# Two-layer graph attention: per-chunk split of mask units between ACT and DVE, an earlier start of chunk 0, reordered layer-1 sign groups, and a finer adjacency check with five buffers

A Trainium2 kernel in raw Bass, reviewed for correctness before it was run.

## The reference

~~~python
import numpy as np
import jax
import jax.numpy as jnp
def _softmax(x, axis=-1):
    return jax.nn.softmax(x, axis=axis)
def _gelu(x):
    return jax.nn.gelu(x, approximate=True)
def _silu(x):
    return jax.nn.silu(x)
def _sigmoid(x):
    return jax.nn.sigmoid(x)
def _layernorm(x, axis=-1, eps=1e-05):
    m = jnp.mean(x, axis=axis, keepdims=True)
    v = jnp.var(x, axis=axis, keepdims=True)
    return (x - m) / jnp.sqrt(v + eps)
def _scatter_add(tgt, idx, src, axis=0):
    return tgt.at[idx].add(src)
def _segment_sum(src, seg, n):
    return jax.ops.segment_sum(src, seg, n)
kernel_name = 'mk_adj_resnorm_d2_adj_r2_dfec11'
def setup_inputs(seed: int=0):
    np.random.seed(seed)
    _w = jnp.asarray
    def _rec_inputs():
        import jax
        import jax.numpy as jnp
        _gk = jax.random.key(seed)
        x = -0.000929 + 1 * jax.random.normal(jax.random.fold_in(_gk, 1), (4096, 128), jnp.float32)
        _a = jax.random.bernoulli(jax.random.fold_in(_gk, 2), 0.000976562, (4096, 4096))
        _a = jnp.logical_or(_a, jnp.swapaxes(_a, -1, -2))
        _a = jnp.logical_or(_a, jnp.eye(4096, dtype=bool))
        adj = _a.astype(jnp.int32)
        return (x, adj)
    x, adj = _rec_inputs()
    def _L0_gnn_setup():
        import jax, jax.numpy as jnp
        import numpy as np
        NEG_INF = -9000000000000000.0
        ALPHA = 0.2
        key = jax.random.key(seed)
        k1, k2, k3, k4 = jax.random.split(key, 4)
        N, F_IN, H, D = (4096, 128, 4, 32)
        h = jax.random.normal(k1, (N, F_IN), dtype=jnp.float32)
        adj = jax.random.randint(k2, (N, N), 0, 2, dtype=jnp.int32)
        W = jax.random.normal(k3, (F_IN, H * D), dtype=jnp.float32) * (1.0 / np.sqrt(F_IN))
        a = jax.random.normal(k4, (1, H, 2 * D), dtype=jnp.float32)
        return {'h': h, 'adj': adj, 'W': W, 'a': a}
    _L0_gnn_all = _L0_gnn_setup()
    _L0_gnn_in = {k: v for k, v in _L0_gnn_all.items() if k in ('W', 'a')}
    del _L0_gnn_all
    def _L1_gnn_setup():
        import jax, jax.numpy as jnp
        import numpy as np
        EPS = 1e-07
        MAX_NORM = 1.0 - 0.001
        ALPHA = 0.2
        NEG_INF = -9000000000000000.0
        def _proj(x, max_norm=MAX_NORM):
            norm = jnp.clip(jnp.linalg.norm(x, axis=-1, keepdims=True), EPS)
            return jnp.where(norm > max_norm, x / norm * max_norm, x)
        def _logmap0(x):
            norm = jnp.clip(jnp.linalg.norm(x, axis=-1, keepdims=True), EPS, 1.0 - EPS)
            return jnp.arctanh(norm) * x / norm
        def _expmap0(v):
            norm = jnp.clip(jnp.linalg.norm(v, axis=-1, keepdims=True), EPS)
            return jnp.tanh(norm) * v / norm
        key = jax.random.key(seed)
        k1, k2, k3 = jax.random.split(key, 3)
        N, D = (6144, 128)
        x = jax.random.normal(k1, (N, D), dtype=jnp.float32) * 0.01
        adj = jax.random.randint(k2, (N, N), 0, 2, dtype=jnp.int32)
        a = jax.random.normal(k3, (2 * D, 1), dtype=jnp.float32) * 0.2
        a = _proj(a, 0.9)
        return {'x': x, 'adj': adj, 'a': a}
    _L1_gnn_all = _L1_gnn_setup()
    _L1_gnn_in = {k: v for k, v in _L1_gnn_all.items() if k in ('a',)}
    del _L1_gnn_all
    return {'x': x, 'adj': adj, 'L0_gnn_W': _L0_gnn_in['W'], 'L0_gnn_a': _L0_gnn_in['a'], 'L1_gnn_a': _L1_gnn_in['a']}
def reference(x, adj, L0_gnn_W, L0_gnn_a, L1_gnn_a):
    import jax
    import jax.numpy as jnp
    def _L0_gnn_ref(h, adj, W, a):
        import jax, jax.numpy as jnp
        import numpy as np
        NEG_INF = -9000000000000000.0
        ALPHA = 0.2
        N = h.shape[0]
        H = a.shape[1]
        D = a.shape[2] // 2
        Wh = (h @ W).reshape(N, H, D)
        a_src = a[0, :, :D]
        a_dst = a[0, :, D:]
        s_src = jnp.einsum('nhd,hd->nh', Wh, a_src)
        s_dst = jnp.einsum('nhd,hd->nh', Wh, a_dst)
        e = s_src[:, None, :] + s_dst[None, :, :]
        e = jnp.where(e >= 0, e, ALPHA * e)
        e = jnp.where(adj[:, :, None] > 0, e, NEG_INF)
        attention = jax.nn.softmax(e, axis=1)
        h_prime = jnp.einsum('ijh,jhd->ihd', attention, Wh)
        return jax.nn.elu(h_prime.reshape(N, H * D))
    def _L1_gnn_ref(x, adj, a):
        import jax, jax.numpy as jnp
        import numpy as np
        EPS = 1e-07
        MAX_NORM = 1.0 - 0.001
        ALPHA = 0.2
        NEG_INF = -9000000000000000.0
        def _proj(x, max_norm=MAX_NORM):
            norm = jnp.clip(jnp.linalg.norm(x, axis=-1, keepdims=True), EPS)
            return jnp.where(norm > max_norm, x / norm * max_norm, x)
        def _logmap0(x):
            norm = jnp.clip(jnp.linalg.norm(x, axis=-1, keepdims=True), EPS, 1.0 - EPS)
            return jnp.arctanh(norm) * x / norm
        def _expmap0(v):
            norm = jnp.clip(jnp.linalg.norm(v, axis=-1, keepdims=True), EPS)
            return jnp.tanh(norm) * v / norm
        D = a.shape[0] // 2
        x_tan = _logmap0(x)
        wh1 = x_tan @ a[:D]
        wh2 = x_tan @ a[D:]
        e = jax.nn.leaky_relu(wh1 + wh2.T, ALPHA)
        scores = jnp.where(adj > 0, e, NEG_INF)
        attention = jax.nn.softmax(scores, axis=1)
        x_tan_prime = attention @ x_tan
        return _proj(_expmap0(x_tan_prime))
    x = _layernorm(x + _L0_gnn_ref(x, adj, L0_gnn_W, L0_gnn_a), axis=-1)
    x = _layernorm(x + _L1_gnn_ref(x, adj, L1_gnn_a), axis=-1)
    return x
_drawn_inputs = setup_inputs
def setup_inputs(seed=0):
    import zlib
    import numpy as np
    out = dict(_drawn_inputs(seed))
    spreads = {}
    factors = {}
    for name, (base, spread) in spreads.items():
        noise = np.random.default_rng([zlib.crc32(name.encode()), seed]).standard_normal(out[name].shape)
        drawn = base * np.exp(spread * noise) if base else spread * noise
        out[name] = jnp.asarray(drawn.astype(out[name].dtype))
    for name, factor in factors.items():
        out[name] = (out[name] * factor).astype(out[name].dtype)
    return out
~~~

## The kernel before

This version passed the check below.

Parts that the change does not touch are left out, as marked.

~~~python
import concourse.bass as bass
from concourse import mybir
from contextlib import ExitStack
F32, BF16, FP8, I32, U8, U16 = (mybir.dt.float32, mybir.dt.bfloat16, mybir.dt.float8e4, mybir.dt.int32, mybir.dt.uint8,
                                mybir.dt.uint16)
ALU = mybir.AluOpType
ACT = mybir.ActivationFunctionType
AXX = mybir.AxisListType.X
P = 128
SLOPE = 0.2
NEG_INF = 9.0e15
EPS = 1e-7
MAX_NORM = 1.0 - 0.001
LN_EPS = 1e-5
BANK = 512
PARTS = 3
TWO = 0x40
BOTH_SIGNS = float(0x8080)
LARGEST_SCORE = (40.0, 75.0)
LEAST_SCORE = (40.0, 100.0)
LARGEST_VARIANCE = 1e30
class Chain:
# ... lines 23 to 41 left out
def two_layer_gat(nc, x, adj, W, a0, a1, out):
    N, F = x.shape
    H, D = a0.shape[1], a0.shape[2] // 2
    T = N // P
    PAIRS = N // (2 * P)
# ... lines 47 to 50 left out
    def paired(ap):
        return ap.rearrange("p (q r) f -> p q (r f)", r=2)
    CT = 8
    C = CT * P
    NC = T // CT
    JU = 4
    UH = T // JU
    U = H * UH
    NB = CT // 2
    SLOTS, ABOVE_SLOTS = 6, 2
    K0 = D + 1
    K1 = F + 1
    W0 = 2 * PARTS * K0
    ON_ACT = [who == "A" for who in H // 2 * ("AVAVAAVA" "AVAAVAAA")]
    NA, ND = sum(ON_ACT), U - sum(ON_ACT)
    DIRECT = [how == "D" for how in H * "DD-D----"]
    GQ = 8
    QT = PAIRS // GQ
    Q = CT * QT
    QUARTERS = 4
    AHEAD = 4
    LAG = 4
    TAKE_AT = 1
    PIECES_AT = [3, 4, 5, 6, 11, 13]
    def groups_at(c, u):
        first, last = (12, 27) if c == 0 else (6, 27)
        if not first <= u <= last or c + 1 == NC:
            return range(0)
        n, k = last - first + 1, u - first
        return range(k * Q // n, (k + 1) * Q // n)
    RT = 4
    R = RT * P
    NR = T // RT
    GT = 8
    NG = T // GT
    HALF = GT // 2
    W1 = 2 * PARTS * K1
    CHECKS = 64
    CHECK = N * N // P // CHECKS
    EARLY = T - CT
    score_rows = nc.dram_tensor("score_rows", (2 * H, N), F32, kind="Internal").ap()
    score_rows1 = nc.dram_tensor("score_rows1", (1, N), F32, kind="Internal").ap()
    general_rows1 = nc.dram_tensor("general_rows1", (1, N), F32, kind="Internal").ap()
    values_kept = nc.dram_tensor("values_kept", (P, T, F), F32, kind="Internal").ap()
    masks_kept = nc.dram_tensor("masks_kept", (NC, P, PAIRS, C // 2), I32, kind="Internal").ap()
    ctx = ExitStack()
    with ctx:
        def sb(name, shape, dt=F32, where=ctx):
            return where.enter_context(nc.sbuf_tensor(name, shape, dt))
        def sem(name):
            return ctx.enter_context(nc.semaphore(name))
        def sems(*names):
            return [sem(n) for n in names]
        ident = sb("ident", [P, P])
# ... lines 105 to 110 left out
        bank = [ctx.enter_context(nc.psum_tensor(f"bank{i}", [P, BANK], F32)) for i in range(8)]
# ... lines 112 to 159 left out
        taken_at = [0]
        def of_ring(*shape):
            size = 1
            for n in shape:
# ... lines 164 to 167 left out
            return ring_f[:, lo:lo + size]
        late_sides = [of_ring(GT, K1).rearrange("p (t k) -> p t k", k=K1) for _ in range(2)]
        early_f = masks[:, 0, T * R + GT * R:2 * T * R].bitcast(F32)
        early_sides = [early_f[:, n * GT * K1:(n + 1) * GT * K1].rearrange("p (t k) -> p t k", k=K1) for n in range(2)]
        evac1 = of_ring(RT, 2, K1).rearrange("p (t b k) -> p t b k", b=2, k=K1)
        mixed1 = of_ring(RT, K1).rearrange("p (t k) -> p t k", k=K1)
        inverse1 = of_ring(RT)
        attended1 = of_ring(RT, F).rearrange("p (t f) -> p t f", f=F)
        fast_close = dict(
            work=of_ring(RT, F).rearrange("p (t f) -> p t f", f=F),
            result=of_ring(2, RT, F).rearrange("p (y t f) -> p y t f", y=2, f=F),
            small=of_ring(8, RT).rearrange("p (k t) -> p k t", t=RT),
            stats=of_ring(RT, 6).rearrange("p (t k) -> p t k", k=6),
            mean_var=of_ring(RT, 2).rearrange("p (t k) -> p t k", k=2))
        check_in = [of_ring(CHECK).bitcast(I32),
                    moving_flat[:, (NG - 1) * GT * W1:(NG - 1) * GT * W1 + 2 * CHECK].bitcast(I32)]
        check_out = [s_rows[:, 1, :].bitcast(FP8)[:, n * CHECK:(n + 1) * CHECK] for n in range(2)]
        s_rows1 = s_rows[:, 0, :].rearrange("p (y i) -> p y i", y=2)
        sides_of_run = [[masks[:, y, b * T * R:(b + 1) * T * R] for b in range(2)] for y in range(2)]
        def j_tile(half, k):
            return half.rearrange("p (q i r) -> p q i r", i=C, r=2)[:, k // 2, :, k % 2]
        def j_tile1(half, j):
            return half.rearrange("p (q i r) -> p q i r", i=R, r=2)[:, j // 2, :, j % 2]
        XPARTS = 4
        x_in = sems(*(f"x_in{k}" for k in range(XPARTS)))
        small_in, ident_zero, ident_ready, ones_ready, ident_b_ready = sems(
            "small_in", "ident_zero", "ident_ready", "ones_ready", "ident_b_ready")
        a_spread, dve_steps, proj_ready, weights_ready, transposed, T_copied, projected, taken = sems(
            "a_spread", "dve_steps", "proj_ready", "weights_ready", "transposed", "T_copied", "projected", "taken")
        s_spread, s_first, scores_turned, scores_copied, exp_given, scores_out, values_out = sems(
            "s_spread", "s_first", "scores_turned", "scores_copied", "exp_given", "scores_out", "values_out")
        cast_asked, cast_given, side_done, a1_taken, turned, turned_out, kept = sems(
            "cast_asked", "cast_given", "side_done", "a1_taken", "turned", "turned_out", "kept")
        quarter_in = sems("quarter_in0", "quarter_in1")
        adj_in = sems(*(f"adj_in{k}" for k in range(AHEAD)))
        s_in = sems("s_head_in0", "s_head_in1")
        s_read_act, s_read_dve = sems("s_read_act", "s_read_dve")
        signs_ready, compared, below_ready, unit_ready, unit_done, acc_ready, acc_taken = sems(
            "signs_ready", "compared", "below_ready", "unit_ready", "unit_done", "acc_ready", "acc_taken")
        elu_asked, elu_given = sems("elu_asked", "elu_given")
        roots_asked, roots_given, logs_asked, logs_given, scores1_ready, factors_asked, exp1_given, scores1_out = sems(
            "roots_asked", "roots_given", "logs_asked", "logs_given", "scores1_ready", "factors_asked", "exp1_given",
            "scores1_out")
        cast1_asked, cast1_given, moving1_ready = sems("cast1_asked", "cast1_given", "moving1_ready")
        mask_in = sems("mask_in0", "mask_in1")
        s_run_in = sems("s_run_in0", "s_run_in1")
        signs1_ready, compared1, below1_ready, group_ready, tile_ready, pair_taken = sems(
            "signs1_ready", "compared1", "below1_ready", "group_ready", "tile_ready", "pair_taken")
        check_loaded = sems("check_loaded0", "check_loaded1")
        minus_ready, check_done, odd_ready, odd_in, flag_ready = sems(
            "minus_ready", "check_done", "odd_ready", "odd_in", "flag_ready")
        turn_bank = [bank[4 + i] for i in range(4)]
        class Closing:
            def __init__(self, name, work, result, small, stats, mean_var, inv_std):
                self.work, self.result, self.small, self.stats, self.mean_var = work, result, small, stats, mean_var
                self.inv_std = inv_std
                self.asked, self.given, self.ready = sems(f"{name}_asked", f"{name}_given", f"{name}_ready")
                self.stored = sems(f"{name}_stored0", f"{name}_stored1")
            def dve(self, step, v, e):
                dve, y = step.engine, e % 2
# ... lines 228 to 279 left out
            def all_stored(self, sp):
                for y in range(2):
                    sp.wait_ge(self.stored[y], 16 * (NR // 2))
        def roots_ask(step, rows, lo, hi, asked):
            dve = step.engine
# ... lines 285 to 341 left out
        fast_closing = Closing("close", inv_std=inv_std, **fast_close)
        def load_quarter(pool, k):
            for q in range(NB):
                pool.dma_start(quarter[:, k % 2, :].rearrange("p (q r n) -> p q r n", r=2, n=C)[:, q, :, :],
                               adj_blocks[:, q, :, k * C:(k + 1) * C]).then_inc(quarter_in[k % 2], 16)
        def load_adj(pool, c, t):
            pool.dma_start(adj_tiles[:, t % AHEAD, :], adj_blocks[:, c * (CT // 2) + t // 2, t % 2, :])\
                .then_inc(adj_in[t % AHEAD], 16)
# ... lines 350 to 356 left out
                dst = turn_bank[n % 4][:, :].bitcast(BF16)
                for b in range(4):
                    for r in range(2):
                        last = pe.transpose(dst[:, (2 * b + r) * P:(2 * b + r + 1) * P],
                                            src[:, 2 * m + r, b * P:(b + 1) * P], ident_b[:, :])
                last.then_inc(turned, 1)
        def take_quarter(act, k):
            for m in range(CT // 2):
                n = k * (CT // 2) + m
                act.wait_ge(turned, n + 1)
                dst = masks[:, 0, :].bitcast(U16).rearrange("p (j i) -> p j i", i=C)
                act.activation(dst[:, 4 * k:4 * k + 4, 2 * m * P:(2 * m + 2) * P],
                               turn_bank[n % 4][:, :].bitcast(U16).rearrange("p (j i) -> p j i", i=2 * P),
                               ACT.Copy, bias=BOTH_SIGNS, scale=float(TWO)).then_inc(turned_out, 1)
        def turn_group(pe, c, q):
            t = q // QT
# ... lines 373 to 381 left out
        def take_group(act, c, q):
# ... lines 383 to 385 left out
            act.activation(dst[:, j:j + GQ, t * P:(t + 1) * P],
                           turn_bank[q % 4][:, :].bitcast(U16).rearrange("p (j i) -> p j i", i=P),
                           ACT.Copy, bias=BOTH_SIGNS, scale=float(TWO)).then_inc(turned_out, 1)
        def weigh_values(dve, h):
            for b in range(2):
# ... lines 391 to 404 left out
                dve.tensor_tensor(all_columns[:, :, h, b, 2, :], parts0[b], all_columns[:, :, h, b, 1, :], ALU.subtract)\
                    .then_inc(side_done, 1)
        def round_part(act, h, q):
            for b in range(2):
                act.wait_ge(cast_asked, 4 * h + 2 * q + b + 1)
                act.activation(all_columns[:, :, h, b, q, :], parts0[b], ACT.Copy).then_inc(cast_given, 1)
        def act_count(u):
            return sum(ON_ACT[:u])
        def direct_count(u):
            return sum(DIRECT[:u])
        def below_slot(c, u):
            return ring[:, (c * U + u) % SLOTS, :]
        def above_count(c, u):
            return c * (U - sum(DIRECT)) + u - direct_count(u)
        def above_slot(c, u):
            return ring[:, SLOTS + above_count(c, u) % ABOVE_SLOTS, :]
        by_above = [c * U + u for c in range(NC) for u in range(U) if not DIRECT[u]]
        def wait_slot(engine, c, u):
            n = c * U + u - SLOTS
            if n >= 0:
                engine.wait_ge(unit_done, n + 1)
        def wait_above_slot(dve, c, u):
            n = above_count(c, u) - ABOVE_SLOTS
            if n >= 0:
                dve.wait_ge(unit_done, by_above[n] + 1)
        def wait_s(engine, c, u):
            h = u // UH
            if c == 0 and h < 2:
                engine.wait_ge(s_first, 2 * (h + 1))
            else:
                engine.wait_ge(s_in[h % 2], c * 32 + 16 * (h // 2))
        def act_unit(act, c, u):
            h, g = divmod(u, UH)
            if g == 0:
                wait_s(act, c, u)
            if not ON_ACT[u]:
                return
            wait_slot(act, c, u)
            below = below_slot(c, u)
            for k in range(JU):
                last = act.activation(j_tile(below, k), s_rows[:, h % 2, :], ACT.Sign,
                                      bias=scores[:, g * JU + k, h:h + 1], saturate=False)
            last.then_inc(signs_ready, 1)
            if g == UH - 1:
                act.wait_ge(signs_ready, c * NA + act_count(u + 1))
                act.sem_inc(s_read_act, 1)
        def dve_compare(dve, c, u):
            h, g = divmod(u, UH)
            wait_slot(dve, c, u)
            below = below_slot(c, u).bitcast(U8)
            for k in range(JU):
                j = g * JU + k
                last = dve.tensor_scalar(j_tile(below, k), s_rows[:, h % 2, :], neg_d[:, h, j:j + 1],
                                         float(TWO), ALU.is_lt, ALU.mult)
            last.then_inc(compared, 1)
        def dve_unit(dve, c, u):
            h, g = divmod(u, UH)
            if g == 0:
                wait_s(dve, c, u)
            if g + 1 < UH and not ON_ACT[u + 1]:
                dve_compare(dve, c, u + 1)
            below = below_slot(c, u).bitcast(I32)
            m = masks[:, c % 2, :].bitcast(I32)[:, g * (JU * C // 4):(g + 1) * (JU * C // 4)]
            done = unit_ready if DIRECT[u] else below_ready
            if c == 0 and h == 0 and g % 2 == 0:
                dve.wait_ge(turned_out, (g // 2 + 1) * (Q // QUARTERS))
            elif c > 0 and u == 0:
                dve.wait_ge(turned_out, (c + 1) * Q)
            if ON_ACT[u]:
                dve.wait_ge(signs_ready, c * NA + act_count(u + 1))
                dve.scalar_tensor_tensor(out=below, in0=below, scalar=1, in1=m, op0=ALU.logical_shift_right,
                                         op1=ALU.bitwise_and).then_inc(done, 1)
            else:
                dve.wait_ge(compared, c * ND + (u + 1 - act_count(u + 1)))
                dve.tensor_tensor(below, below, m, ALU.bitwise_and).then_inc(done, 1)
                if all(ON_ACT[u + 1:(h + 1) * UH]):
                    dve.sem_inc(s_read_dve, 1)
            if not DIRECT[u]:
                dve.wait_ge(below_ready, c * (U - sum(DIRECT)) + (u + 1 - direct_count(u + 1)))
                wait_above_slot(dve, c, u)
                dve.tensor_tensor(above_slot(c, u).bitcast(I32), m, below, ALU.bitwise_xor).then_inc(unit_ready, 1)
        def pe_unit(pe, c, u):
            h, g = divmod(u, UH)
            if c == 0 and g == 0:
                pe.wait_ge(side_done, 2 * (h + 1))
            pe.wait_ge(unit_ready, c * U + (u + 1))
            below = below_slot(c, u)
            for t in range(CT):
                b, at = t // 2, (t % 2) * W0
                if g == 0 and t % 2 == 0 and (c > 0 or h > 0):
                    pe.wait_ge(acc_taken, c * (H * NB) + ((h - 1) * NB + b + 1))
                for k in range(JU):
                    j = g * JU + k
                    mine = slice(t * P, (t + 1) * P)
                    of_below = j_tile(below, k)[:, mine]
                    if DIRECT[u]:
                        of_all = j_tile(masks[:, c % 2, :], j)[:, mine]
                        weighed = ((of_all, 0, PARTS * K0), (of_below, 0, W0))
                    else:
                        weighed = ((j_tile(above_slot(c, u), k)[:, mine], 0, PARTS * K0), (of_below, PARTS * K0, W0))
                    for mask, lo, hi in weighed:
                        first = j == 0 and t % 2 == 0 and mask is weighed[0][0]
                        last = pe.matmul(bank[b][:, at + lo:at + hi], mask, moving[:, j, h, lo:hi],
                                         start=first, stop=(j == T - 1), skip_group_check=True)
                if g == UH - 1 and t % 2 == 1:
                    last.then_inc(acc_ready, 1)
                elif t == CT - 1:
                    last.then_inc(unit_done, 1)
            if g == UH - 1:
                pe.wait_ge(acc_ready, c * (H * NB) + (h + 1) * NB)
                pe.sem_inc(unit_done, 1)
# ... lines 516 to 559 left out
        def round_part1(act, g, q):
            sides = early_sides if g == 0 else late_sides
            for b in range(2):
                act.wait_ge(cast1_asked, 4 * g + 2 * q + b + 1)
                act.activation(moving_part(g, b, q), sides[b], ACT.Copy).then_inc(cast1_given, 1)
        def signs(act, e, g):
            y = e % 2
            if g == 0:
# ... lines 568 to 570 left out
                elif e == 1:
                    act.wait_ge(unit_done, NC * U)
            for k in range(GT if e == 0 else HALF):
                j = g * GT + k
# ... lines 575 to 577 left out
        def split_group(dve, e, g):
# ... lines 579 to 585 left out
            if e > 0:
# ... lines 587 to 590 left out
                last.then_inc(compared1, 1)
            dve.wait_ge(signs1_ready, e * NG + (g + 1))
            mine, here = words(below, g * GT, on_act), words(above, g * GT, on_act)
            dve.scalar_tensor_tensor(out=mine, in0=mine, scalar=1, in1=here, op0=ALU.logical_shift_right,
                                     op1=ALU.bitwise_and).then_inc(below1_ready, 1)
            if e > 0:
                dve.wait_ge(compared1, (e - 1) * NG + (g + 1))
                mine, here = words(below, g * GT + HALF, HALF), words(above, g * GT + HALF, HALF)
                dve.tensor_tensor(mine, mine, here, ALU.bitwise_and).then_inc(below1_ready, 1)
            dve.wait_ge(below1_ready, g + 1 if e == 0 else NG + 2 * ((e - 1) * NG + g + 1))
            dve.tensor_tensor(words(above, g * GT, GT), words(above, g * GT, GT), words(below, g * GT, GT),
                              ALU.bitwise_xor).then_inc(group_ready, 1)
        def take_run(step, e):
# ... lines 604 to 611 left out
            mine = slice(e * RT, (e + 1) * RT)
            dve.wait_ge(exp1_given, 4 if e < EARLY // RT else 8)
            flat = evac1.rearrange("p t b k -> p (t b) k")
            step(dve.tensor_tensor(flat, flat, over(factors1[:, mine, :].rearrange("p t b -> p (t b)"), 2 * RT, K1), ALU.mult))
            step(dve.tensor_tensor(mixed1, evac1[:, :, 1, :], evac1[:, :, 0, :], ALU.subtract))
            step(dve.reciprocal(inverse1, mixed1[:, :, F]))
            step(dve.tensor_tensor(attended1, mixed1[:, :, 0:F], over(inverse1, RT, F), ALU.mult))
            fast_closing.dve(step, attended1, e)
        def check_part(act, k):
            act.wait_ge(check_loaded[k % 2], 16 * (k // 2 + 1))
            if k >= 2:
                act.wait_ge(check_done, k - 1)
            act.activation(check_out[k % 2], check_in[k % 2], ACT.Square, bias=minus_one[:, 0:1], scale=2.0,
                           accum_out=checks[:, k:k + 1], saturate=False).then_inc(check_done, 1)
        def late_scores(sp, n):
            lo, hi = (0, EARLY) if n == 0 else (EARLY, T)
            sp.wait_ge(scores1_ready, n + 1)
            sp.dma_start(score_rows1[0:1, lo * P:hi * P].rearrange("o (t p) -> p (o t)", p=P), s1[:, lo:hi],
                         allow_slow_non_contiguous=True)\
                .then_inc(scores1_out, 16)
        def load_masks(sp, e):
            per = C // R
            words = slice((e % per) * R // 2, (e % per + 1) * R // 2)
            sp.dma_start(sides_of_run[e % 2][0].bitcast(I32).rearrange("p (q i) -> p q i", i=R // 2),
                         masks_kept[e // per, :, :, words]).then_inc(mask_in[e % 2], 16)
        def load_s1(sp, e):
            sp.dma_start(s_rows1[:, e % 2, :], score_rows1[0:1, e * R:(e + 1) * R].broadcast_to([P, R]))\
                .then_inc(s_run_in[e % 2], 16)
        def late_exp(act, n):
            lo, hi = (0, EARLY) if n == 0 else (EARLY, T)
            act.wait_ge(scores1_ready, n + 1)
            act.activation(above_d1[:, lo:hi], d1[:, lo:hi], ACT.Exp).then_inc(exp1_given, 1)
            act.activation(below_d1[:, lo:hi], d1[:, lo:hi], ACT.Exp, scale=SLOPE).then_inc(exp1_given, 1)
            act.wait_ge(factors_asked, n + 1)
            act.activation(factors1[:, lo:hi, 0], rows[:, 0, lo:hi], ACT.Exp, scale=1.0 - SLOPE).then_inc(exp1_given, 1)
            act.activation(factors1[:, lo:hi, 1], rows[:, 1, lo:hi], ACT.Exp, scale=SLOPE - 1.0).then_inc(exp1_given, 1)
        def raise_flag(step):
            dve = step.engine
            dve.wait_ge(check_done, CHECKS)
            dve.wait_ge(exp1_given, 8)
            flat = scores[:, :, :].rearrange("p t k -> p (t k)")
# ... lines 653 to 673 left out
        with nc.Block() as block:
            @block.sync
            def _(sp):
# ... lines 677 to 683 left out
                sp.wait_ge(scores_copied, 1)
                sp.dma_start(score_rows.rearrange("k (t p) -> t k p", p=P), turned_scores).then_inc(scores_out, 16)
                sp.wait_ge(taken, T // 2)
                sp.dma_start(values_kept, values).then_inc(values_out, 16)
                sp.wait_ge(scores_out, 16)
                def keep(c):
                    sp.wait_ge(turned_out, (c + 1) * Q)
# ... lines 691 to 698 left out
                for c in range(NC):
# ... lines 700 to 704 left out
                    if c + 1 < NC:
                        load_s(c + 1, 0)
                sp.wait_ge(kept, 16 * NC)
                sp.wait_ge(unit_done, (NC - 1) * U)
                load_masks(sp, 0)
                late_scores(sp, 0)
                sp.wait_ge(scores1_out, 16)
                sp.wait_ge(s_read_act, (NC - 1) * H + 3)
                sp.wait_ge(s_read_dve, (NC - 1) * H + 3)
                load_s1(sp, 0)
                load_s1(sp, 1)
                sp.wait_ge(unit_done, NC * U)
                load_masks(sp, 1)
                late_scores(sp, 1)
# ... lines 719 to 730 left out
            def _(pool):
                pool.memset(ones, 1.0).then_inc(ones_ready, 1)
                pool.memset(ident[:, :], 0.0).then_inc(ident_zero, 1)
                pool.wait_ge(ident_zero, 1)
                pool.affine_select(out=ident[:, :], in_=ident[:, :], compare_op=ALU.not_equal, fill=1.0, base=0,
                                   pattern=[[-1, P]], channel_multiplier=1).then_inc(ident_ready, 1)
                pool.wait_ge(ident_ready, 1)
                pool.tensor_copy(ident_b[:, :], ident[:, :]).then_inc(ident_b_ready, 1)
                pool.memset(minus_one[:, :], -1.0).then_inc(minus_ready, 1)
                pool.wait_ge(x_in[XPARTS - 2], 16)
                load_quarter(pool, 0)
                pool.wait_ge(x_in[XPARTS - 1], 16)
                load_quarter(pool, 1)
                for k in range(2, QUARTERS):
                    pool.wait_ge(turned, (k - 1) * (Q // QUARTERS))
                    load_quarter(pool, k)
                for c in range(1, NC):
                    for t in range(CT):
                        if c == 1 and t < AHEAD:
                            pool.wait_ge(turned, (QUARTERS - 1 + t // 2) * (Q // QUARTERS))
                        else:
                            pool.wait_ge(turned, c * Q + (t - AHEAD + 1) * QT)
                        load_adj(pool, c, t)
                pool.wait_ge(unit_done, NC * U)
                for k in range(CHECKS):
                    if k >= 2:
                        pool.wait_ge(check_done, k - 1)
                    pool.dma_start(check_in[k % 2], adj_flat[:, k * CHECK:(k + 1) * CHECK]).then_inc(check_loaded[k % 2], 16)
            @block.tensor
            def _(pe):
                pe.wait_ge(small_in, 48)
                pe.wait_ge(ones_ready, 1)
                pe.matmul(bank[2][:, 0:2 * F], ones[0:1, :], a_row, start=True, stop=True)
                pe.matmul(bank[3][:, 0:2 * F], ones[0:1, :], a1_row, start=True, stop=True).then_inc(a_spread, 1)
# ... lines 765 to 801 left out
                last.then_inc(scores_turned, 1)
                pe.wait_ge(s_first, 4)
                turn_quarter(pe, 0)
                pe.wait_ge(scores_copied, 1)
                for c in range(NC):
                    for u in range(U):
                        if c == 0 and u in (1, 3, 5):
                            turn_quarter(pe, u // 2 + 1)
                        for q in groups_at(c, u):
                            turn_group(pe, c + 1, q)
                        pe_unit(pe, c, u)
                for e in range(NR):
                    if e == 0:
                        pe.wait_ge(acc_taken, NC * H * NB)
                        for j in range(T):
                            if j % GT == 0:
                                pe.wait_ge(group_ready, j // GT + 1)
                                pe.wait_ge(moving1_ready, 2 * (j // GT + 1))
                            for t in range(RT):
                                for side in range(2):
# ... lines 822 to 828 left out
                    for t in range(RT):
                        pe.wait_ge(pair_taken, (e - 1) * RT + (t + 1))
                        for j in range(T):
                            if t == 0 and j % GT == 0:
                                pe.wait_ge(group_ready, e * NG + (j // GT + 1))
                            for side in range(2):
                                last = pe.matmul(bank[2 * t + side][:, 0:PARTS * K1],
# ... lines 836 to 840 left out
            def _(act):
# ... lines 842 to 852 left out
                act.activation(above_d[:, :, :], by_head(0), ACT.Exp).then_inc(exp_given, 1)
                act.activation(below_d[:, :, :], by_head(0), ACT.Exp, scale=SLOPE).then_inc(exp_given, 1)
                act.activation(lift[:, :, :], by_head(H), ACT.Exp, scale=1.0 - SLOPE).then_inc(exp_given, 1)
                act.wait_ge(scores_turned, 1)
                for k in range(2):
                    last = act.activation(turned_scores[:, 4 * k:4 * k + 4, :].rearrange("t k p -> t (k p)"),
                                          bank[k][0:T, :], ACT.Copy)
                last.then_inc(scores_copied, 1)
                round_part(act, 0, 0)
                take_quarter(act, 0)
                round_part(act, 0, 1)
                for c in range(NC):
                    for u in range(U):
                        act_unit(act, c, u)
                        for q in groups_at(c, u - LAG):
                            if q == 0 and c == 0:
                                act.wait_ge(side_done, 2 * H)
                                act.wait_ge(values_out, 16)
                            elif q == 0:
                                act.wait_ge(unit_done, c * U)
                                act.wait_ge(kept, c * 16)
                            take_group(act, c + 1, q)
                        if c == 0:
                            if u in (1, 3, 5):
                                round_part(act, u // 2 + 1, 0)
                            if u in (2, 4, 6):
                                round_part(act, u // 2, 1)
                                if u == 4:
                                    act.wait_ge(scores_out, 16)
                                take_quarter(act, u // 2)
                        if c > 0 and u == 4:
                            elu_exp(act, c - 1)
                        if c == NC - 1:
                            if u == 18:
                                act.wait_ge(roots_asked, 1)
                                act.activation(rows[:, 2:4, 0:EARLY], rows[:, 0:2, 0:EARLY], ACT.Sqrt).then_inc(roots_given, 1)
# ... lines 889 to 892 left out
                                late_exp(act, 0)
                            if u == 27:
                                round_part1(act, 0, 0)
                            if u == 29:
                                round_part1(act, 0, 1)
                signs(act, 0, 0)
                round_part1(act, 1, 0)
                round_part1(act, 1, 1)
                signs(act, 0, 1)
                elu_exp(act, NC - 1)
                round_part1(act, 2, 0)
                round_part1(act, 2, 1)
                signs(act, 0, 2)
                act.wait_ge(roots_asked, 2)
                act.activation(rows[:, 2:4, EARLY:T], rows[:, 0:2, EARLY:T], ACT.Sqrt).then_inc(roots_given, 1)
                act.wait_ge(logs_asked, 2)
                act.activation(rows[:, 8:10, EARLY:T], rows[:, 8:10, EARLY:T], ACT.Ln).then_inc(logs_given, 1)
                late_exp(act, 1)
                round_part1(act, 3, 0)
                round_part1(act, 3, 1)
                signs(act, 0, 3)
                for g in range(NG):
                    signs(act, 1, g)
                act.wait_ge(minus_ready, 1)
                done = 0
                for e in range(NR):
                    fast_closing.act(act, e)
                    for g in range(NG):
                        if e + 2 < NR:
                            signs(act, e + 2, g)
                        while done < min(CHECKS, CHECKS * (e * NG + g + 1) // (NG * (NR - 2))):
                            check_part(act, done)
                            done += 1
            @block.vector
            def _(dve):
                step = Chain(dve, dve_steps)
                dve.wait_ge(a_spread, 1)
                w_heads = proj[:, 0:F].rearrange("p (h d) -> p h d", h=H)
                a_heads = bank[2][:, 0:2 * F].rearrange("p (h k d) -> p h k d", h=H, k=2)
# ... lines 932 to 943 left out
                    dve.tensor_copy(values[:, 2 * n:2 * n + 2, :], two[:, :, 0:F])
                    dve.tensor_copy(scores[:, 2 * n:2 * n + 2, :], two[:, :, F:F + 2 * H]).then_inc(taken, 1)
                dve.wait_ge(taken, T // 2)
                step(dve.tensor_scalar(neg_d[:, :, :].rearrange("p h t -> p t h"), scores[:, :, 0:H], -1.0, None, ALU.mult))
                weigh_values(dve, 0)
                take_high(dve, 0)
                take_middle(dve, 0)
                def close_piece(c, n):
                    if n == 0:
                        dve.wait_ge(elu_given, c + 1)
                        summed_at[0] = hidden_sum(step, attended, work, c)
                    elif n == 1:
                        step.need(summed_at[0])
                        summed_at[0] = moments(step, work, stats)
                    elif n == 2:
                        step.need(summed_at[0])
                        summed_at[0] = centre(step, work, stats, mean_var, c)
                    else:
                        step.need(summed_at[0])
                        summed_at[0] = dot(step, work, c, n - 3)
# ... lines 964 to 974 left out
                for c in range(NC):
                    for u in range(U):
# ... lines 977 to 990 left out
                        if c == NC - 1:
# ... lines 992 to 1001 left out
                            if u == 23:
                                dve.wait_ge(kept, 16 * (NC - 1))
                                dve.wait_ge(unit_done, (NC - 1) * U)
                                weigh_group(dve, 0)
                            if u == 26:
# ... lines 1007 to 1010 left out
                take_head(step, NC - 1, H - 1)
                dve.wait_ge(unit_done, NC * U)
                weigh_group(dve, 1)
                take_high1(dve, 1)
# ... lines 1015 to 1065 left out
        B = N // BANK
# ... lines 1067 to 1072 left out
        class General:
# ... lines 1074 to 1090 left out
            def wait_loaded(self, engine):
                engine.wait_ge(self.loaded, 32 if self.heads > 1 else 16)
            def dve(self, dve):
                heads, width = self.heads, self.width
# ... lines 1095 to 1169 left out
        with nc.Block() as block:
# ... lines 1171 to 1184 left out
            def _(dve):
                with flagged(dve):
# ... lines 1187 to 1189 left out
                    for c in range(NC):
                        source = summed[:, c * CT:(c + 1) * CT, :]
                        dve.tensor_scalar(g_work, source, 0.0, None, ALU.min).then_inc(g_elu_asked, 1)
                        dve.wait_ge(g_elu_given, c + 1)
                        step.need(hidden_sum(step, source, g_work, c))
# ... lines 1195 to 1230 left out
_INS = ['x', 'adj', 'L0_gnn_W', 'L0_gnn_a', 'L1_gnn_a']
_OUTS = [((4096, 128), 'float32')]
def kernel(**inputs):
# ... lines 1234 to 1239 left out
    for name in _INS:
        a = _np.ascontiguousarray(inputs[name])
        arrays[f"in_{name}_dram"] = a
        args.append(nc.dram_tensor(f"in_{name}_dram", a.shape, _mybir.dt.from_np(a.dtype), kind="ExternalInput").ap())
    for i, (shape, dtype) in enumerate(_OUTS):
        dt = _mybir.dt.from_np(_np.dtype(dtype))
        args.append(nc.dram_tensor(f"out_{i}_dram", shape, dt, kind="ExternalOutput").ap())
# ... lines 1247 to 1250 left out
~~~

## The change

The change balances the engines chunk by chunk: `ON_ACT` and `DIRECT` become tables over all `NC * U` units, and every count of increments becomes cumulative. Chunk 0 starts sooner, because DVE compares unit 0 itself while ACT interleaves quarter evacuation with rounding, and PE turns each quarter one unit earlier. At the layer boundary ACT issues its sign groups ahead of the rounding casts, so that DVE can split run 0 without waiting. The adjacency check moves to 128 smaller pieces, with five load buffers and four output buffers, run after the signs of each run.

~~~diff
--- before.py
+++ after.py
@@ -60,11 +60,18 @@
     SLOTS, ABOVE_SLOTS = 6, 2
     K0 = D + 1
     K1 = F + 1
     W0 = 2 * PARTS * K0
-    ON_ACT = [who == "A" for who in H // 2 * ("AVAVAAVA" "AVAAVAAA")]
-    NA, ND = sum(ON_ACT), U - sum(ON_ACT)
-    DIRECT = [how == "D" for how in H * "DD-D----"]
+    ON_ACT = [who == "A" for who in
+              "VAVAAVAA" "AVAVAAVA" "AVAVAAVA" "AVAVAAVA"
+              "AVAVAAVA" "AVAAVAAA" "AVAVAAVA" "AVAAVAAA"
+              "AVAVAAVA" "AVAAVAAA" "AVAVAAVA" "AVAAVAAA"
+              "AVAAVAAA" "AVAAVAAA" "AVAAVAAA" "AAAAVAAA"]
+    DIRECT = [how == "D" for how in
+              "DDDDDDDD" "DD-D----" "DD-D----" "DD-D----"
+              "DD-D----" "DD------" "DD-D----" "DD------"
+              "DD-D----" "DD------" "DD-D----" "DD------"
+              "DD-DD-D-" "DD-DD-D-" "DD-DD-D-" "DD-D-D--"]
     GQ = 8
     QT = PAIRS // GQ
     Q = CT * QT
     QUARTERS = 4
@@ -84,9 +91,9 @@
     GT = 8
     NG = T // GT
     HALF = GT // 2
     W1 = 2 * PARTS * K1
-    CHECKS = 64
+    CHECKS = 128
     CHECK = N * N // P // CHECKS
     EARLY = T - CT
     score_rows = nc.dram_tensor("score_rows", (2 * H, N), F32, kind="Internal").ap()
     score_rows1 = nc.dram_tensor("score_rows1", (1, N), F32, kind="Internal").ap()
@@ -178,11 +185,13 @@
             result=of_ring(2, RT, F).rearrange("p (y t f) -> p y t f", y=2, f=F),
             small=of_ring(8, RT).rearrange("p (k t) -> p k t", t=RT),
             stats=of_ring(RT, 6).rearrange("p (t k) -> p t k", k=6),
             mean_var=of_ring(RT, 2).rearrange("p (t k) -> p t k", k=2))
-        check_in = [of_ring(CHECK).bitcast(I32),
-                    moving_flat[:, (NG - 1) * GT * W1:(NG - 1) * GT * W1 + 2 * CHECK].bitcast(I32)]
-        check_out = [s_rows[:, 1, :].bitcast(FP8)[:, n * CHECK:(n + 1) * CHECK] for n in range(2)]
+        free = (NG - 1) * GT * W1
+        check_in = [of_ring(CHECK).bitcast(I32) for _ in range(2)] + \
+            [moving_flat[:, free + n * 2 * CHECK:free + (n + 1) * 2 * CHECK].bitcast(I32) for n in range(3)]
+        CB = len(check_in)
+        check_out = [s_rows[:, 1, :].bitcast(FP8)[:, n * CHECK:(n + 1) * CHECK] for n in range(4)]
         s_rows1 = s_rows[:, 0, :].rearrange("p (y i) -> p y i", y=2)
         sides_of_run = [[masks[:, y, b * T * R:(b + 1) * T * R] for b in range(2)] for y in range(2)]
         def j_tile(half, k):
             return half.rearrange("p (q i r) -> p q i r", i=C, r=2)[:, k // 2, :, k % 2]
@@ -212,9 +221,9 @@
         mask_in = sems("mask_in0", "mask_in1")
         s_run_in = sems("s_run_in0", "s_run_in1")
         signs1_ready, compared1, below1_ready, group_ready, tile_ready, pair_taken = sems(
             "signs1_ready", "compared1", "below1_ready", "group_ready", "tile_ready", "pair_taken")
-        check_loaded = sems("check_loaded0", "check_loaded1")
+        check_loaded = sems(*(f"check_loaded{n}" for n in range(CB)))
         minus_ready, check_done, odd_ready, odd_in, flag_ready = sems(
             "minus_ready", "check_done", "odd_ready", "odd_in", "flag_ready")
         turn_bank = [bank[4 + i] for i in range(4)]
         class Closing:
@@ -359,10 +368,10 @@
                     for r in range(2):
                         last = pe.transpose(dst[:, (2 * b + r) * P:(2 * b + r + 1) * P],
                                             src[:, 2 * m + r, b * P:(b + 1) * P], ident_b[:, :])
                 last.then_inc(turned, 1)
-        def take_quarter(act, k):
-            for m in range(CT // 2):
+        def take_quarter(act, k, some=range(CT // 2)):
+            for m in some:
                 n = k * (CT // 2) + m
                 act.wait_ge(turned, n + 1)
                 dst = masks[:, 0, :].bitcast(U16).rearrange("p (j i) -> p j i", i=C)
                 act.activation(dst[:, 4 * k:4 * k + 4, 2 * m * P:(2 * m + 2) * P],
@@ -407,19 +416,19 @@
         def round_part(act, h, q):
             for b in range(2):
                 act.wait_ge(cast_asked, 4 * h + 2 * q + b + 1)
                 act.activation(all_columns[:, :, h, b, q, :], parts0[b], ACT.Copy).then_inc(cast_given, 1)
-        def act_count(u):
-            return sum(ON_ACT[:u])
-        def direct_count(u):
-            return sum(DIRECT[:u])
+        def act_count(c, u):
+            return sum(ON_ACT[:c * U + u])
+        def dve_count(c, u):
+            return c * U + u - act_count(c, u)
         def below_slot(c, u):
             return ring[:, (c * U + u) % SLOTS, :]
         def above_count(c, u):
-            return c * (U - sum(DIRECT)) + u - direct_count(u)
+            return c * U + u - sum(DIRECT[:c * U + u])
         def above_slot(c, u):
             return ring[:, SLOTS + above_count(c, u) % ABOVE_SLOTS, :]
-        by_above = [c * U + u for c in range(NC) for u in range(U) if not DIRECT[u]]
+        by_above = [n for n in range(NC * U) if not DIRECT[n]]
         def wait_slot(engine, c, u):
             n = c * U + u - SLOTS
             if n >= 0:
                 engine.wait_ge(unit_done, n + 1)
@@ -436,18 +445,18 @@
         def act_unit(act, c, u):
             h, g = divmod(u, UH)
             if g == 0:
                 wait_s(act, c, u)
-            if not ON_ACT[u]:
+            if not ON_ACT[c * U + u]:
                 return
             wait_slot(act, c, u)
             below = below_slot(c, u)
             for k in range(JU):
                 last = act.activation(j_tile(below, k), s_rows[:, h % 2, :], ACT.Sign,
                                       bias=scores[:, g * JU + k, h:h + 1], saturate=False)
             last.then_inc(signs_ready, 1)
             if g == UH - 1:
-                act.wait_ge(signs_ready, c * NA + act_count(u + 1))
+                act.wait_ge(signs_ready, act_count(c, u + 1))
                 act.sem_inc(s_read_act, 1)
         def dve_compare(dve, c, u):
             h, g = divmod(u, UH)
             wait_slot(dve, c, u)
@@ -460,28 +469,28 @@
         def dve_unit(dve, c, u):
             h, g = divmod(u, UH)
             if g == 0:
                 wait_s(dve, c, u)
-            if g + 1 < UH and not ON_ACT[u + 1]:
+            if g + 1 < UH and not ON_ACT[c * U + u + 1]:
                 dve_compare(dve, c, u + 1)
             below = below_slot(c, u).bitcast(I32)
             m = masks[:, c % 2, :].bitcast(I32)[:, g * (JU * C // 4):(g + 1) * (JU * C // 4)]
-            done = unit_ready if DIRECT[u] else below_ready
+            done = unit_ready if DIRECT[c * U + u] else below_ready
             if c == 0 and h == 0 and g % 2 == 0:
                 dve.wait_ge(turned_out, (g // 2 + 1) * (Q // QUARTERS))
             elif c > 0 and u == 0:
                 dve.wait_ge(turned_out, (c + 1) * Q)
-            if ON_ACT[u]:
-                dve.wait_ge(signs_ready, c * NA + act_count(u + 1))
+            if ON_ACT[c * U + u]:
+                dve.wait_ge(signs_ready, act_count(c, u + 1))
                 dve.scalar_tensor_tensor(out=below, in0=below, scalar=1, in1=m, op0=ALU.logical_shift_right,
                                          op1=ALU.bitwise_and).then_inc(done, 1)
             else:
-                dve.wait_ge(compared, c * ND + (u + 1 - act_count(u + 1)))
+                dve.wait_ge(compared, dve_count(c, u + 1))
                 dve.tensor_tensor(below, below, m, ALU.bitwise_and).then_inc(done, 1)
-                if all(ON_ACT[u + 1:(h + 1) * UH]):
+                if all(ON_ACT[c * U + u + 1:c * U + (h + 1) * UH]):
                     dve.sem_inc(s_read_dve, 1)
-            if not DIRECT[u]:
-                dve.wait_ge(below_ready, c * (U - sum(DIRECT)) + (u + 1 - direct_count(u + 1)))
+            if not DIRECT[c * U + u]:
+                dve.wait_ge(below_ready, above_count(c, u + 1))
                 wait_above_slot(dve, c, u)
                 dve.tensor_tensor(above_slot(c, u).bitcast(I32), m, below, ALU.bitwise_xor).then_inc(unit_ready, 1)
         def pe_unit(pe, c, u):
             h, g = divmod(u, UH)
@@ -496,9 +505,9 @@
                 for k in range(JU):
                     j = g * JU + k
                     mine = slice(t * P, (t + 1) * P)
                     of_below = j_tile(below, k)[:, mine]
-                    if DIRECT[u]:
+                    if DIRECT[c * U + u]:
                         of_all = j_tile(masks[:, c % 2, :], j)[:, mine]
                         weighed = ((of_all, 0, PARTS * K0), (of_below, 0, W0))
                     else:
                         weighed = ((j_tile(above_slot(c, u), k)[:, mine], 0, PARTS * K0), (of_below, PARTS * K0, W0))
@@ -617,12 +626,12 @@
             step(dve.reciprocal(inverse1, mixed1[:, :, F]))
             step(dve.tensor_tensor(attended1, mixed1[:, :, 0:F], over(inverse1, RT, F), ALU.mult))
             fast_closing.dve(step, attended1, e)
         def check_part(act, k):
-            act.wait_ge(check_loaded[k % 2], 16 * (k // 2 + 1))
-            if k >= 2:
-                act.wait_ge(check_done, k - 1)
-            act.activation(check_out[k % 2], check_in[k % 2], ACT.Square, bias=minus_one[:, 0:1], scale=2.0,
+            act.wait_ge(check_loaded[k % CB], 16 * (k // CB + 1))
+            if k >= 4:
+                act.wait_ge(check_done, k - 3)
+            act.activation(check_out[k % 4], check_in[k % CB], ACT.Square, bias=minus_one[:, 0:1], scale=2.0,
                            accum_out=checks[:, k:k + 1], saturate=False).then_inc(check_done, 1)
         def late_scores(sp, n):
             lo, hi = (0, EARLY) if n == 0 else (EARLY, T)
             sp.wait_ge(scores1_ready, n + 1)
@@ -752,11 +761,11 @@
                             pool.wait_ge(turned, c * Q + (t - AHEAD + 1) * QT)
                         load_adj(pool, c, t)
                 pool.wait_ge(unit_done, NC * U)
                 for k in range(CHECKS):
-                    if k >= 2:
-                        pool.wait_ge(check_done, k - 1)
-                    pool.dma_start(check_in[k % 2], adj_flat[:, k * CHECK:(k + 1) * CHECK]).then_inc(check_loaded[k % 2], 16)
+                    if k >= CB:
+                        pool.wait_ge(check_done, k - CB + 1)
+                    pool.dma_start(check_in[k % CB], adj_flat[:, k * CHECK:(k + 1) * CHECK]).then_inc(check_loaded[k % CB], 16)
             @block.tensor
             def _(pe):
                 pe.wait_ge(small_in, 48)
                 pe.wait_ge(ones_ready, 1)
@@ -804,9 +813,9 @@
                 turn_quarter(pe, 0)
                 pe.wait_ge(scores_copied, 1)
                 for c in range(NC):
                     for u in range(U):
-                        if c == 0 and u in (1, 3, 5):
+                        if c == 0 and u in (0, 2, 4):
                             turn_quarter(pe, u // 2 + 1)
                         for q in groups_at(c, u):
                             turn_group(pe, c + 1, q)
                         pe_unit(pe, c, u)
@@ -858,13 +867,18 @@
                     last = act.activation(turned_scores[:, 4 * k:4 * k + 4, :].rearrange("t k p -> t (k p)"),
                                           bank[k][0:T, :], ACT.Copy)
                 last.then_inc(scores_copied, 1)
                 round_part(act, 0, 0)
-                take_quarter(act, 0)
+                take_quarter(act, 0, range(2))
                 round_part(act, 0, 1)
+                take_quarter(act, 0, range(2, 4))
+                act_unit(act, 0, 0)
+                act_unit(act, 0, 1)
+                take_quarter(act, 1)
                 for c in range(NC):
                     for u in range(U):
-                        act_unit(act, c, u)
+                        if c > 0 or u > 1:
+                            act_unit(act, c, u)
                         for q in groups_at(c, u - LAG):
                             if q == 0 and c == 0:
                                 act.wait_ge(side_done, 2 * H)
                                 act.wait_ge(values_out, 16)
@@ -876,11 +890,13 @@
                             if u in (1, 3, 5):
                                 round_part(act, u // 2 + 1, 0)
                             if u in (2, 4, 6):
                                 round_part(act, u // 2, 1)
-                                if u == 4:
-                                    act.wait_ge(scores_out, 16)
-                                take_quarter(act, u // 2)
+                            if u == 2:
+                                act.wait_ge(scores_out, 16)
+                                take_quarter(act, 2)
+                            if u == 4:
+                                take_quarter(act, 3)
                         if c > 0 and u == 4:
                             elu_exp(act, c - 1)
                         if c == NC - 1:
                             if u == 18:
@@ -895,35 +911,35 @@
                                 round_part1(act, 0, 0)
                             if u == 29:
                                 round_part1(act, 0, 1)
                 signs(act, 0, 0)
+                signs(act, 0, 1)
                 round_part1(act, 1, 0)
                 round_part1(act, 1, 1)
-                signs(act, 0, 1)
                 elu_exp(act, NC - 1)
+                signs(act, 0, 2)
                 round_part1(act, 2, 0)
                 round_part1(act, 2, 1)
-                signs(act, 0, 2)
                 act.wait_ge(roots_asked, 2)
                 act.activation(rows[:, 2:4, EARLY:T], rows[:, 0:2, EARLY:T], ACT.Sqrt).then_inc(roots_given, 1)
                 act.wait_ge(logs_asked, 2)
                 act.activation(rows[:, 8:10, EARLY:T], rows[:, 8:10, EARLY:T], ACT.Ln).then_inc(logs_given, 1)
                 late_exp(act, 1)
                 round_part1(act, 3, 0)
+                signs(act, 0, 3)
                 round_part1(act, 3, 1)
-                signs(act, 0, 3)
                 for g in range(NG):
                     signs(act, 1, g)
                 act.wait_ge(minus_ready, 1)
                 done = 0
                 for e in range(NR):
                     fast_closing.act(act, e)
-                    for g in range(NG):
-                        if e + 2 < NR:
+                    if e + 2 < NR:
+                        for g in range(NG):
                             signs(act, e + 2, g)
-                        while done < min(CHECKS, CHECKS * (e * NG + g + 1) // (NG * (NR - 2))):
-                            check_part(act, done)
-                            done += 1
+                    while done < min(CHECKS, CHECKS * (e + 1) // (NR - 1)):
+                        check_part(act, done)
+                        done += 1
             @block.vector
             def _(dve):
                 step = Chain(dve, dve_steps)
                 dve.wait_ge(a_spread, 1)
@@ -946,8 +962,10 @@
                 dve.wait_ge(taken, T // 2)
                 step(dve.tensor_scalar(neg_d[:, :, :].rearrange("p h t -> p t h"), scores[:, :, 0:H], -1.0, None, ALU.mult))
                 weigh_values(dve, 0)
                 take_high(dve, 0)
+                wait_s(dve, 0, 0)
+                dve_compare(dve, 0, 0)
                 take_middle(dve, 0)
                 def close_piece(c, n):
                     if n == 0:
                         dve.wait_ge(elu_given, c + 1)
~~~

## The check

The check is the build for the chip, then a run in the instruction-level simulator with its race detector on. The run must end, and the outputs must be finite and agree with the reference within bounds. The ways it can end:

A. it passes
B. a data race: two accesses to the same memory (SBUF, PSUM or DRAM) that nothing orders, a PSUM bank conflict among them
C. a semaphore race: a wait that different increments can meet, or an increment or clear that is not ordered with a wait and can change what the wait sees
D. deadlock or hang: instructions wait on each other for ever, whether the build finds the cycle, the simulator stops, or the run times out
E. NaN or inf turns up in an output or on the way
F. wrong values: finite, but they differ from the reference by more than the check allows
G. a read of memory that was never written or still holds another tile's data, or an access out of bounds
H. the build refuses the kernel: no space, an operand or instruction that the hardware rules do not allow, or a check of the builder such as low-precision accumulation
I. the chip stops the program with an error

## The review, before the run

Constants: T=32, NC=4, U=32, C=1024, R=512, GT=8, NG=4, K1=129, W1=774, CHECK=1024, CB=5.

**Unit tables.**
- Both tables hold 128 letters.
- Only unit (0,0) opens a head with V, and `dve_compare(dve, 0, 0)` covers it. Every head ends in A and holds at least one V, so `s_read_act` and `s_read_dve` still rise once per head.
- `act_count`, `dve_count` and `above_count(c, u + 1)` are prefix sums matching the order of increments. `by_above` matches `above_slot`.
- Every head opens with D at j=0, and in either branch `start` still falls on the first matmul of each bank, since `first` asks only for j=0, an even t and the first mask.
- The extra DIRECT units read `masks[:, c % 2, :]`. Chunk c+1 fills the other half, and later overwrites of chunk 3's half wait on `unit_done`.

**Chunk 0 start.**
- `turned_out` still rises in the order n=0..15.
- PE turns quarter 1 at u=0, which needs ACT's quarter 0. That needs `round_part(act, 0, 1)`, hence `take_high(dve, 0)`, which precedes the new compare. No cycle.
- - Quarters 2 and 3 at PE u=2 and u=4 need units 0–1 and 2–3: ACT has already issued the signs of units 1 and 3, and DVE compares units 0 and 2 itself.
- The `scores_out` wait still precedes `take_quarter(act, 2)`.

**Check buffers.**
- The two ring pieces total the old 2048 words.
- The `moving_flat` pieces span 18576 to 24720, and layer 0 needs 32·4·198 = 25344 elements.
- Four outputs of 1024 bytes fill the 4096-byte `s_rows[:, 1, :]`.
- Reuse waits `k - 3` for outputs and `k - CB + 1` for loads are exact, with one DMA in flight per semaphore.
- All 128 checks now end at e=6 instead of e=5. This would deadlock only if `raise_flag` precedes `take_run(6)` on DVE. That call is not shown.

**Layer-1 sign order: the least trusted place.** `signs(act, 0, g)` writes the below half of run 0, `sides_of_run[0][1]` = `masks[:, 0, 16384:32768]`, 4096 bytes per group:
- group 0: 16384–20480
- group 1: 20480–24576
- group 2: 24576–28672

`early_f` starts at `T * R + GT * R` = 20480. Each early side is 8·129·4 = 4128 bytes, so `early_sides[0]` is 20480–24608. Group 0 was kept clear of it by design, while group 1 lies on top of it.

The early sides serve group 0's three-part split. ACT rounds them with `round_part1(act, 0, 0)` at u=27 and `round_part1(act, 0, 1)` at u=29. As in layer 0, DVE then subtracts the middle part from the same sides to form the low part, after `cast1_given` reaches 4. That DVE read comes after ACT's last cast of group 0.

Before the change, `round_part1(act, 1, 0)` and `(1, 1)` preceded `signs(act, 0, 1)`. Their waits, `act.wait_ge(cast1_asked, 4 * g + 2 * q + b + 1)`, need values 5 to 8. DVE raises those only after it has left group 0, so they were the ordering edge.

Now `signs(act, 0, 1)` follows `signs(act, 0, 0)` directly. The last `cast1_asked` value ACT has awaited is 4. The other waits do not help:
- - `act_unit` at u=31 waits on other engines only for `unit_done` ≥ 122, which is unit u=25. DVE's remaining group-0 work sits at u=26 or later.
- The run-0 score load behind `s_run_in` needs only head 2 of the last chunk.
- The visible guard inside `if g == 0:` concerns e=1, and the lines left out have little room for a wait at g=1.

So ACT's Sign writes to bytes 20480–24576 and DVE's read of `early_sides[0]` are ordered by nothing. `cast1_given` runs from ACT to DVE, the wrong direction. In an unlucky order the low part is garbage as well. `signs(act, 0, 2)` still follows the group-1 casts and is safe.

Chances: A 0.12, B 0.73, C 0.02, D 0.05, E 0.01, F 0.03, G 0.02, H 0.02, I 0.00

Forecast: B

## The result

The version failed with a data race.

~~~text
RaceCondition: Single-core race (core 0)
WRITE(masks) without proper synchronization with prior op READ(masks) which is DVE instruction #662, but this WRITE is only synchronized with DVE instructions through #653.
Prior Instruction I-14326 : DVE TensorTensor wait:S[cast1_given]>=3 out=[dt.bfloat16@adj_tiles_set+258:[[8192, 128], [774, 8], [1, 129]]] in=[dt.float32@masks_set+5120:[[16384, 128], [1, 1032]], dt.bfloat16@adj_tiles_set+129:[[8192, 128], [774, 8], [1, 129]]] op=AluOpType.subtract  update:S[moving1_ready]++1
Current Instruction I-12473 : ACT Activation out=[dt.float8e4@masks_set+20480:[[65536, 128], [2, 512]]] in=[dt.float32@s_rows_set:[[2048, 128], [1, 512]], dt.float32@adj_tiles_set+3520:[[4096, 128], [1, 1]], 1, 0] func=ActivationFunctionType.Sign 
~~~

## The repair

A later version passed the same check. Against the failing version:

~~~diff
--- before.py
+++ after.py
@@ -906,18 +906,19 @@
                                 act.wait_ge(logs_asked, 1)
                                 act.activation(rows[:, 8:10, 0:EARLY], rows[:, 8:10, 0:EARLY], ACT.Ln).then_inc(logs_given, 1)
                             if u == 23:
                                 late_exp(act, 0)
                             if u == 27:
                                 round_part1(act, 0, 0)
                             if u == 29:
                                 round_part1(act, 0, 1)
                 signs(act, 0, 0)
+                act.wait_ge(moving1_ready, 2)
                 signs(act, 0, 1)
                 round_part1(act, 1, 0)
                 round_part1(act, 1, 1)
                 elu_exp(act, NC - 1)
                 signs(act, 0, 2)
                 round_part1(act, 2, 0)
                 round_part1(act, 2, 1)
                 act.wait_ge(roots_asked, 2)
                 act.activation(rows[:, 2:4, EARLY:T], rows[:, 0:2, EARLY:T], ACT.Sqrt).then_inc(roots_given, 1)
~~~

## Why

**The fault.** The change moves `signs(act, 0, 1)` from after the two group-1 casts to directly after `signs(act, 0, 0)`. That removed the only edge keeping run 0's sign group 1 behind DVE's last read of `early_sides[0]`, which shares its bytes.

**Where the two meet.** `early_f = masks[:, 0, T * R + GT * R:2 * T * R].bitcast(F32)` starts at byte 32·512 + 8·512 = 20480. `early_sides[0]` holds 8·129 = 1032 floats, so it covers bytes 20480–24608. The tool's read is `dt.float32@masks_set+5120` with 1032 elements, and 5120·4 = 20480.

Run 0's below half starts at T·R = 16384. Group 1 begins at j = g·GT = 8, and `j_tile1` puts tile 8 at (8//2)·2·512 = 4096 past that, again byte 20480. The tool's write is `dt.float8e4@masks_set+20480:[[65536, 128], [2, 512]]`. This is the first Sign of `signs(act, 0, 1)`, with k=0.

**What the read is.** The output is at `adj_tiles_set+258` and the second input at `+129`. With 129 columns per part these are parts 2 and 1 of side b=0. The instruction is therefore group 0's low-part subtraction for b=0. It waits for `S[cast1_given]>=3`, the middle cast of b=0 in `round_part1(act, 0, 1)`, and it raises `moving1_ready`.

**Why nothing ordered them.** `cast1_given` makes DVE wait for ACT, not ACT for DVE. Before `signs(act, 0, 1)`, the highest `cast1_asked` value ACT has awaited is 4, from `4 * g + 2 * q + b + 1` with g=0, q=1, b=1. DVE raises that when it asks for a cast, before it subtracts the result.

In the passing version, `round_part1(act, 1, 0)` and `round_part1(act, 1, 1)` came first and awaited `cast1_asked` 5 to 8. DVE raises those in group 1, after group 0's subtractions. The reorder left ACT synchronised with DVE only through #653, while the read is #662.

**The repair.** Its one line, `act.wait_ge(moving1_ready, 2)`, stands just before `signs(act, 0, 1)`. PE's `pe.wait_ge(moving1_ready, 2 * (j // GT + 1))` shows two increments per group, so the value 2 means both low-part subtractions of group 0 have finished. By then ACT's own casts from those sides have finished too, since DVE waited on `cast1_given`.

This is a cure. The awaited semaphore is raised by the racing read itself. It adds no cycle, as the passing run shows: all of group 0's casts are already issued by ACT at u=27 and u=29. The new order is otherwise kept, so ACT still issues group 1's signs before group 1's casts.

The diff against the failing version has only this line. The unit tables, the new start of chunk 0, the cumulative counts, the 128 checks and their buffers, and the other moves in the sign order all stand in the version that passed. None of them caused this failure.

**Not settled.** The evidence does not say which DVE instruction is #653. It does not show whether the simulated order of the two accesses would have given wrong numbers, since the detector reports missing order.

## On a chip

Yes, it can do harm: "Trainium Architecture — The Big Picture" in the Trainium skill states that engines run in parallel and are ordered only by semaphores, so ACT could put sign bytes over the fp32 sides before DVE subtracts from them. By the code, group 0's low parts, and with them layer 1's sums, would then be wrong without any error. How often the timing would bring this about is not shown (not run).

## The review in hindsight

The forecast and the place were right. The deciding step was laying the byte ranges side by side (`early_sides[0]` at 20480–24608, group 1 at 20480–24576). The review then asked which wait had kept them apart before: `cast1_asked` 5 to 8, awaited only by the two `round_part1` calls that the change put behind the signs.

One detail was inexact. The review has DVE subtract "after `cast1_given` reaches 4" and says that "That DVE read comes after ACT's last cast of group 0". The reported read, of side b=0, waits for `cast1_given` 3, which is ACT's last cast of that side and not of the group. The conclusion does not move, since that semaphore orders DVE after ACT and never the reverse.

The possible deadlock at e=6, left open because the call of `raise_flag` is not shown, is closed by the later pass, which keeps the 128 checks.

## What to carry to other kernels

When a change reorders calls on one engine, list the waits inside each call that moved later: they may have been the only thing ordering an earlier call against another engine. For every buffer that borrows another's bytes, write both byte ranges and, for each engine that reads the old contents, find what holds the next writer behind its last read: for example a semaphore that this read, or a later compute instruction of the same engine, raises and the writer awaits. A handshake that makes the reader wait for the writer's engine does not hold that engine back; check that the writer's engine awaits an increment that shows the reads finished, for example one attached to the reads themselves, as the wait on `moving1_ready` does here, or one on a later compute instruction of the reader's engine, as `cast1_asked` 5 to 8 did before the change.
